# A change to a kernel

A Trainium2 kernel in raw Bass. Each change is traced through the code before it is run; then its result is given, and at the end why.

## The inputs

From the reference program:

~~~python
kernel_name = 'mk_vit_tower_d2_tok_img1024_r4_d8ce14'
~~~

The reference program's inputs, by name, type and shape:

~~~text
x: float32 [16, 3, 96, 96]
L0_tok_W_lin: float32 [256, 768]
L0_tok_b_lin: float32 [256]
L0_tok_class_token: float32 [1, 1, 256]
L0_tok_position_embeddings: float32 [1, 37, 256]
L0_attn_w_q: float32 [256, 1024]
L0_attn_w_k: float32 [256, 1024]
L0_attn_w_v: float32 [256, 1024]
L0_attn_w_o: float32 [1024, 256]
L0_attn_rel_bias_table: float32 [32, 16]
L0_ffn_router_w: float32 [7, 256]
L0_ffn_w_gate: float32 [7, 256, 1024]
L0_ffn_w_up: float32 [7, 256, 1024]
L0_ffn_w_down: float32 [7, 1024, 256]
L0_ffn_sw_gate: float32 [1, 256, 1024]
L0_ffn_sw_up: float32 [1, 256, 1024]
L0_ffn_sw_down: float32 [1, 1024, 256]
L1_attn_W_delta: float32 [256, 256]
L1_attn_b_delta: float32 [256]
L1_attn_W_value: float32 [256, 256]
L1_attn_b_value: float32 [256]
L1_ffn_W_r: float32 [256, 256]
L1_ffn_W_k: float32 [256, 256]
L1_ffn_W_v: float32 [256, 256]
L1_ffn_mu_r: float32 [256]
L1_ffn_mu_k: float32 [256]
~~~

## The kernel

This version passes the check below. Parts that the changes do not touch are left out, as marked.

~~~python
import math
from contextlib import ExitStack
import numpy as np
import concourse.bass as bass
from concourse import mybir
F32 = mybir.dt.float32
F32R = mybir.dt.float32r
ACT = mybir.ActivationFunctionType
ALU = mybir.AluOpType
AX = mybir.AxisListType
P = 128
B = 16
# ... lines 13 to 15 left out
T = NP + 1
N = B * T
D = 256
KD = D // P
FP = 3 * PATCH * PATCH
KF = FP // P
HEADS = 16
DH = 64
# ... lines 24 to 29 stand in the diff
NX = E + 1
C = 2
NC = N // C
BC = B // C
# ... lines 34 to 39 stand in the diff
T2 = 2 * T
RT = 64
QR = RT + T
VR = T2 + T
SC = 8 * T2
SLOTS = 256
ST = SLOTS // P
W1 = KD * HID
BUCKETS = 32
EPS = 1e-5
MC = [(0, 0), (1, 0), (0, 1), (1, 1)]
PB_POS, PB_CLS, PB_BLIN, PB_BD, PB_BV, PB_MUR, PB_MUK, PB_WR = 0, 74, 76, 78, 80, 82, 84, 86
PB = PB_WR + KD * E
CB_ID, CB_TRI, CB_OH = 0, P, P + E * E
CB_R = CB_OH + 100
# ... lines 55 to 60 left out
CB = CB_R + RB
FRONT = 12
BACK = KH * C - FRONT
YROWS = E * SLOTS
def pat(a, off, *dims):
    return bass.AP(a.tensor, a.offset + off, [list(a.ap[0])] + [list(d) for d in dims])
def vit_tower(nc, blocks, par, const, table, w_q, w_k, w_v, w_o, w_gate, w_up, w_down, w_l1, out):
    ctx = ExitStack()
    with ctx:
        def sb(name, cols, dt=F32):
            return ctx.enter_context(nc.sbuf_tensor(name, [P, cols], dt))
        def sem(name):
            return ctx.enter_context(nc.semaphore(name))
        ws = sb("w_stage", 3 * W1)
        vreg = sb("v_region", PAIRS * INNER)
        hT = sb("hT", KD * N)
        xnf = sb("xn_f32", KD * NT)
        xc = sb("x_centred", KD * N)
        sq = sb("x_squared", KD * N)
        rstd = sb("rstd", N)
        eps = sb("eps", 1)
        qb = sb("q_buf", 2 * NT)
        kb = sb("k_buf", 2 * N)
        sreg = sb("s_region", 3072)
        ptb = sb("probs_T", 2 * 592)
        bias = sb("bias_pair", HEADS * T)
        stat = sb("softmax_stats", 3 * 3 * 8)
        pb = sb("params", PB)
        cb = sb("consts", CB)
        tb = sb("bias_table", HEADS)
# ... lines 91 to 93 left out
        wh = sb("w_hi", 3 * W1, F32R)
        wl = sb("w_lo", 3 * W1, F32R)
        cr = sb("c_region", 2 * HP * N, F32R)
# ... lines 97 to 102 stand in the diff
        FB = D + NP * B
        def wlin_s(k):
            return vreg[:, k * FB:k * FB + D]
        def patch_s(k):
# ... lines 107 to 114 stand in the diff
        gh_h, gh_l = cr[:, 0:KH * SLOTS], cr[:, KH * SLOTS:2 * KH * SLOTS]
        G = KD * SLOTS
        r0 = 2 * KH * SLOTS
# ... lines 118 to 120 left out
        r0 += 4 * G
        bh_h, bh_l = cr[:, r0:r0 + BACK * NC], cr[:, r0 + BACK * NC:r0 + 2 * BACK * NC]
        r0 += 2 * BACK * NC
        assert r0 <= 2 * HP * N
# ... lines 125 to 134 left out
        def hot(st, c, n0=0, n1=NC):
            return (xh, xl)[st][:, c * NT + n0:c * NT + n1]
# ... lines 137 to 141 left out
        rcb = cb[:, CB_R:CB]
        comb, count = vreg[:, r1:r1 + 40], vreg[:, r1 + 40:r1 + 41]
        row_f, tok_w = vreg[:, r1 + 41:r1 + 51], vreg[:, r1 + 56:r1 + 66]
        L1AT = (HID // 2, HID + HID // 2, W1 + HID // 2, W1 + HID + HID // 2)
        def last_w(i, k, m):
            o = (L1AT[i] if i < 4 else 2 * W1 + KH // 2 * D) + k * D + m * P
            return ws[:, o:o + P]
        tmp = [vreg[:, o:o + KD * N] for o in [L1W + k * KD * N for k in range(4)] + [0, KD * N]]
        silu_k, prod_k = ptb[:, 2 * NC:4 * NC], sreg[:, 4 * G:4 * G + 2 * NC]
# ... lines 151 to 157 stand in the diff
        assert XT[-1][1] == TT * KD
        LG0, POS0, TOT0 = 0, 48, 88
        def route_bank(t):
            return 7 if t < TA else 6
        count_i = ctx.enter_context(nc.sbuf_tensor("count_i", [P, 1], mybir.dt.int32))
# ... lines 163 to 169 stand in the diff
            "d_zero d_rows d_x1 d_x2 xt_mm xt_ok sel_set pos_mm count_set rows_set acc_ok acc1_ok "
            "g_mm g_silu g_mul g_hi g_lo xg_mm g_xh g_xl g_y y_ok r_scaled mixed spread_mm hot_ok slot_ok yw_hi yw_lo merged "
            "b_mm b_silu b_mul b_hi b_lo b_dn "
            "rt_mm rt_shift rt_exp dve_chain comb_set cb_mm cb_ev "
            "up_lo dn0_hi dn0_lo gu_mm silu_ok gate_mul "
# ... lines 175 to 180 stand in the diff
        HALVES = ("g0", "u0", "g1", "u1")
        PARTS = HALVES + ("dn",)
        d_e = {n: sem(f"d_{n}") for n in PARTS}
        hi_e = {n: sem(f"hi_{n}") for n in PARTS}
        lo_e = {n: sem(f"lo_{n}") for n in PARTS}
        d_y = [sem(f"d_y{i}") for i in range(2)]
        d_back = [sem(f"d_back{t}") for t in range(TT)]
        def bank(k, cols=512, off=0):
            return ps[:, k, off:off + cols]
        def chunk(a, c, width=N):
            return pat(a, c * NC, [width, KD], [1, NC])
        def piece(a, n, rows=KH):
            if n == "dn":
                return a[:, 2 * W1:2 * W1 + rows * D]
            return pat(a[:], (n[0] == "u") * W1 + int(n[1]) * (HID // 2), [HID, KD], [1, HID // 2])
        def tokens(t):
            return min(P, N - t * P)
        def unit(u):
            return (u // KH, u % KH) if u < KH else (1, u - KH + KH * C - FRONT if u < FRONT else u - FRONT)
        def image(half, j, b, a):
            return 8 * half + 4 * j + 2 * b + a
        def tiles8(t):
            return pat(sreg[0:QR, :], (t % 3) * SC, [T2, 8], [1, T])
        def context_of(a, hp, c):
# ... lines 205 to 212 stand in the diff
            if L == 1:
                return bank(6, NC, P * c)
            return bank((4 if L != 2 else 5) + 2 * c, NC)
        def mean_bank(L, c):
            if L == 2:
                return bank(4 + 2 * c, NC)
            return bank(6, NC, P) if L == 1 and c == 1 else bank(2 * c, NC)
        block = ctx.enter_context(nc.Block())
        @block.sync
        def _(sp):
            for k in range(KF):
                r = slice(k * FB, (k + 1) * FB)
                sp.dma_start(vreg[:, r], blocks[:, r]).then_inc(d_patch[k], 16)
            sp.dma_start(pb[:], par).then_inc(s["d_par"], 16)
            sp.dma_start(cb[:], const).then_inc(s["d_const"], 16)
            sp.dma_start(tb[0:BUCKETS, :], table).then_inc(s["d_table"], 16)
            def part(p):
                return ws[:, p * W1:(p + 1) * W1]
            def rows(w, k):
                return w.rearrange("(k p) n -> p k n", p=P)
# ... lines 233 to 250 stand in the diff
                    sp.dma_start(piece(ws, n, rows).rearrange("p (k n) -> p k n", k=rows),
                                 w_down[x].rearrange("(k p) n -> p k n", p=P)[:, 0:rows, :]).then_inc(d_e[n], 16)
                else:
                    w, j = (w_gate if n[0] == "g" else w_up), int(n[1])
                    sp.dma_start(piece(ws, n),
                                 w[x].rearrange("(k p) n -> p k n", p=P)[:, :, j * (HID // 2):(j + 1) * (HID // 2)]
                                 ).then_inc(d_e[n], 16)
            def reload(n, e, rows=KH):
                sp.wait_ge(lo_e[n], e)
                load(n, e, rows)
            sp.wait_ge(w_lo[0], 1)
            sp.wait_ge(s["up_lo"], 3)
            load("g0", 0)
            sp.wait_ge(w_lo[1], 1)
            sp.wait_ge(s["up_lo"], 2)
# ... lines 266 to 268 left out
            sp.wait_ge(w_lo[2], 2)
# ... lines 270 to 273 left out
            sp.wait_ge(s["d_rows"], 16 * 2 * TT)
            sp.dma_start(x_rows[:, 0:G].rearrange("p (s n) -> p s n", s=ST),
                         xrows[0:SLOTS, :].rearrange("(s p) n -> p s n", p=P)).then_inc(s["d_x1"], 16)
            sp.dma_start(x_rows[:, G:E * G].rearrange("p (s n) -> p s n", n=D),
# ... lines 278 to 287 left out
            sp.wait_ge(lo_e["g1"], NX)
            sp.wait_ge(lo_e["u1"], NX)
            sp.dma_start(pat(ws[:], L1AT[0], [HID, 4], [1, KD * D]),
                         w_l1[:, 0:4 * KD * D].rearrange("p (i n) -> p i n", i=4)).then_inc(s["d_l1"], 16)
            reload("dn", NX, KH // 2)
            sp.dma_start(ws[:, 2 * W1 + KH // 2 * D:2 * W1 + KH // 2 * D + KD * D],
                         w_l1[:, 4 * KD * D:L1W]).then_inc(s["d_l1"], 16)
            for c in range(C):
                sp.wait_ge(s["out_ok"] if c else s["out0_ok"], KD)
                sp.dma_start(out.rearrange("(m p) n -> p m n", p=P)[:, :, c * NC:(c + 1) * NC],
                             chunk(tmp[5], c)).then_inc(s["d_out"], 16)
            sp.wait_ge(s["d_out"], 16 * C)
        @block.gpsimd
        def _(pool):
            g = nc.gpsimd
            g.memset(zero[:], 0.0).then_inc(s["const_set"], 1)
            g.memset(ones[:], 1.0 / D).then_inc(s["const_set"], 1)
            g.memset(eps[:], EPS).then_inc(s["const_set"], 1)
            for a in (xnf, xh, xl):
# ... lines 307 to 312 stand in the diff
                                ALU.subtract).then_inc(lo_e[n], 1)
            def down_low(e, rows=KH):
                pool.wait_ge(hi_e["dn"], e + 1)
                g.tensor_tensor(piece(wl, "dn", rows), piece(ws, "dn", rows), piece(wh, "dn", rows).bitcast(F32),
                                ALU.subtract).then_inc(lo_e["dn"], 1)
            for p in (2, 1, 0):
                r = slice(p * W1 + W1 // 2, (p + 1) * W1)
                pool.wait_ge(w_hi[p], 2 if p == 2 else 1)
                if p == 0:
                    pool.wait_ge(s["ln_lo"], 1)
                g.tensor_tensor(wl[:, r], ws[:, r], wh[:, r].bitcast(F32), ALU.subtract).then_inc(s["up_lo"], 1)
            for t in range(2 * HP + 1):
# ... lines 325 to 335 left out
                if 4 <= t < 8:
                    r = slice(2 * W1 + (t - 4) * W1 // 4, 2 * W1 + (t - 3) * W1 // 4)
                    pool.wait_ge(w_hi[2], 3)
                    w = g.tensor_tensor(wl[:, r], ws[:, r], wh[:, r].bitcast(F32), ALU.subtract)
# ... lines 340 to 343 left out
            for k in range(KD):
                if k == 1:
                    pool.wait_ge(s["gate_mul"], 1)
                r = slice(W1 + k * HID + HID // 2, W1 + (k + 1) * HID)
                w = g.tensor_tensor(wl[:, r], ws[:, r], wh[:, r].bitcast(F32), ALU.subtract)
# ... lines 349 to 378 left out
            with pool.Else():
                def dense_expert(e):
# ... lines 381 to 386 left out
                    def low(u):
                        pool.wait_ge(s["hid_hi"], e * 16 + (u + 1 - BACK))
                        g.tensor_tensor(hid_l[:, (u % 4) * NC:(u % 4 + 1) * NC],
                                        wprod_b[:, (u % 2) * NC:(u % 2 + 1) * NC],
                                        hid_h[:, (u % 4) * NC:(u % 4 + 1) * NC].bitcast(F32),
                                        ALU.subtract).then_inc(s["hid_lo"], 1)
# ... lines 393 to 401 left out
                def weighted_expert(e):
                    g.tensor_copy(cbe, cbc[:, bass.ds((e - 1) * N, N)]).then_inc(s["cbe_set"], 1)
# ... lines 404 to 413 left out
            for c in range(C):
# ... lines 415 to 424 left out
        def _(act):
# ... lines 426 to 429 left out
            def w_high(p, n):
                a.activation(wh[:, p * W1:p * W1 + n], ws[:, p * W1:p * W1 + n], ACT.Copy).then_inc(w_hi[p], 1)
            for k in range(FULL, KF):
                act.wait_ge(d_patch[k], 16)
                for o, x, n in ((wh, wlin_s(k), D), (patch_h, patch_s(k), B * NP)):
                    a.activation(o[:, k * n:(k + 1) * n], x, ACT.Copy).then_inc(s["tok_hi"], 1)
            act.wait_ge(d_w[2], 16)
# ... lines 437 to 442 stand in the diff
                act.wait_ge(s["ln_xc"], 2 * L + c + 1)
                a.activation(chunk(sq[:], c), chunk(xc[:], c), ACT.Square).then_inc(s["ln_sq"], 1)
            def root(L, c):
                r = rstd[:, c * NC:(c + 1) * NC]
                act.wait_ge(s["ln_var"], 2 * L + c + 1)
                a.activation(r, var_bank(L, c), ACT.Ln, bias=eps[:, 0:1]).then_inc(s["ln_log"], 1)
                act.wait_ge(s["ln_log"], 2 * L + c + 1)
                a.activation(r, r, ACT.Exp, scale=-0.5).then_inc(s["ln_rs"], 1)
            def high(L, c):
                act.wait_ge(s["ln_xn"], 2 * L + c + 1)
                a.activation(chunk(xh[:], c, NT), chunk(xnf[:], c, NT), ACT.Copy).then_inc(s["ln_hi"], 1)
            def norm(L):
                square(L, 0)
                square(L, 1)
# ... lines 457 to 476 stand in the diff
                if hp >= 2:
                    act.wait_ge(s["sc_mm"], 2 * hp - 2)
                a.activation(qb[:, (hp % 2) * NT + c * NC:(hp % 2) * NT + (c + 1) * NC], bank(qk_bank(n), NC),
                             ACT.Copy).then_inc(s["q_ev"], 1)
            def k_evac(n):
# ... lines 482 to 485 left out
                a.activation(kb[:, (hp % 2) * N + c * NC:(hp % 2) * N + (c + 1) * NC], bank(qk_bank(n) + 1, NC),
                             ACT.Copy).then_inc(s["k_ev"], 1)
# ... lines 488 to 490 left out
            for t in range(2 * HP + 2):
                if t >= 2:
# ... lines 493 to 496 left out
                    a.activation(pat(ptb[0:VR, :], (v % 2) * NC, [T, 8], [1, T]),
                                 pat(ps[0:VR, 2, :], 0, [RT, 8], [1, T]), ACT.Copy).then_inc(s["pt_ev"], 1)
# ... lines 499 to 501 left out
                if t == 3:
                    act.wait_ge(d_w[2], 32)
                    w_high(2, W1)
# ... lines 505 to 513 stand in the diff
                    a.activation(context_of(ctx_h, hp, c), context_banks(), ACT.Copy).then_inc(s["ctx_hi"], 1)
            def piece_high(n, e, rows=KH):
                act.wait_ge(d_e[n], e * 16 + 16)
                a.activation(piece(wh, n, rows), piece(ws, n, rows), ACT.Copy).then_inc(hi_e[n], 1)
            def shared_down_high(i, done):
                h = slice(2 * W1 + i * W1 // 2, 2 * W1 + (i + 1) * W1 // 2)
                act.wait_ge(d_e["dn"], 16)
                a.activation(wh[:, h], ws[:, h], ACT.Copy).then_inc(done, 1)
# ... lines 522 to 525 left out
            high(1, 0)
# ... lines 527 to 536 left out
            def shared_high(u):
# ... lines 538 to 540 left out
                a.activation(hid_h[:, (u % 4) * NC:(u % 4 + 1) * NC], prod_b[:, (u % 2) * NC:(u % 2 + 1) * NC],
                             ACT.Copy).then_inc(s["hid_hi"], 1)
            def tokens_copy(i):
                n0, n1, b, o = XT[i]
                act.wait_ge(s["xt_mm"], i + 1)
                a.activation(xt_f[:, n0 * P:n1 * P], bank(b, (n1 - n0) * P, o), ACT.Copy).then_inc(s["xt_ok"], 1)
# ... lines 547 to 569 left out
            def rows_high(e):
                act.wait_ge(s["xg_mm"], e)
                src = bank(0) if e == 1 else pat(bank(4), SLOTS, [512, KD], [1, SLOTS])
                a.activation(xg(e)[0], src, ACT.Copy).then_inc(s["g_xh"], 1)
# ... lines 574 to 583 left out
            def back_high(i):
                act.wait_ge(s["b_mul"], i + 1)
                a.activation(bh_h[:, i * NC:(i + 1) * NC], prod_k[:, (i % 2) * NC:(i % 2 + 1) * NC],
                             ACT.Copy).then_inc(s["b_hi"], 1)
# ... lines 588 to 599 left out
            def dense_expert(e):
                def high(u):
                    act.wait_ge(s["weighted"], e * 16 + (u - 13))
                    act.wait_ge(s["dn_mm"], e * 16 + (u - 3 - BACK))
                    a.activation(hid_h[:, (u % 4) * NC:(u % 4 + 1) * NC], wprod_b[:, (u % 2) * NC:(u % 2 + 1) * NC],
                                 ACT.Copy).then_inc(s["hid_hi"], 1)
# ... lines 606 to 611 left out
            with act.If(act.value_load(count_i[0:1, 0:1]) <= SLOTS):
                def gathered_expert(e):
# ... lines 614 to 618 left out
                    def high(i):
                        act.wait_ge(s["g_mul"], x * 4 + (i + 1))
                        a.activation(gh_h[:, i * G:(i + 1) * G], prod_g[:, (i % 2) * G:(i % 2 + 1) * G],
                                     ACT.Copy).then_inc(s["g_hi"], 1)
# ... lines 623 to 654 left out
                    a.activation(y_s[:, o:o + D], bank(4, D), ACT.Copy).then_inc(s["y_ok"], 1)
# ... lines 656 to 697 left out
            def deltas(c):
                for m in range(KD):
                    i = KD * c + m
                    act.wait_ge(s["ra_mm"], 4 * c + m + 1)
                    a.activation(tmp[0][:, m * N + c * NC:m * N + (c + 1) * NC], bank(4 + i, NC), ACT.Sigmoid,
                                 bias=pb[:, PB_BD + m:PB_BD + m + 1]).then_inc(s["ra_sig"], 1)
                for m in range(KD):
                    r = slice(m * N + c * NC, m * N + (c + 1) * NC)
                    act.wait_ge(s["ra_sig"], 4 * c + m + 1)
                    a.activation(tmp[2][:, r], tmp[0][:, r], ACT.Copy, scale=-1.0, bias=1.0).then_inc(s["ra_sig"], 1)
            def previous(c):
                act.wait_ge(s["ln_xn"], 8 + 2 * c)
                for m in range(KD):
                    a.activation(pat(tmp[1], m * N + c * NC, [T, BC], [1, T]),
                                 pat(xnf[:], m * XW + c * BC * (T + 1), [T + 1, BC], [1, T]),
                                 ACT.Copy, scale=small[:, 6 + m:7 + m]).then_inc(s["mix_mul"], 1)
# ... lines 714 to 738 left out
        def _(dve):
# ... lines 740 to 747 left out
            def w_low(p, n):
                return sub(wl[:, p * W1:p * W1 + n], ws[:, p * W1:p * W1 + n],
                           wh[:, p * W1:p * W1 + n]).then_inc(w_lo[p], 1)
            for k in range(FULL, KF):
                for j, (o, x, h, n) in enumerate(((wl, wlin_s(k), wh, D), (patch_l, patch_s(k), patch_h, B * NP))):
                    r = slice(k * n, (k + 1) * n)
                    dve.wait_ge(s["tok_hi"], 2 * (k - FULL) + j + 1)
                    sub(o[:, r], x, h[:, r]).then_inc(s["tok_lo"], 1)
# ... lines 756 to 758 left out
            v.tensor_copy(pat(hT[:], 0, [N, KD], [T, B]),
                          pat(small[:], 0, [1, KD], [0, B])).then_inc(s["cls_set"], 1)
            for i, (m, c) in enumerate(MC):
                dve.wait_ge(s["tok_mm"], i + 1)
                v.scalar_tensor_tensor(out=pat(hT[:], m * N + c * NC + 1, [T, BC], [1, NP]),
# ... lines 764 to 766 left out
                                       op0=ALU.add, op1=ALU.add).then_inc(s["h_ready"], 1)
            def centre(L, c):
                dve.wait_ge(s["ln_mean"], 2 * L + c + 1)
                v.tensor_tensor(chunk(xc[:], c), chunk(hT[:], c), pat(mean_bank(L, c), 0, [0, KD], [1, NC]),
                                ALU.subtract).then_inc(s["ln_xc"], 1)
            def normal(L, c):
                dve.wait_ge(s["ln_rs"], 2 * L + c + 1)
                v.tensor_tensor(chunk(xnf[:], c, NT), chunk(xc[:], c), pat(rstd[:], c * NC, [0, KD], [1, NC]),
                                ALU.mult).then_inc(s["ln_xn"], 1)
            def low(L, c):
                dve.wait_ge(s["ln_hi"], 2 * L + c + 1)
                sub(chunk(xl[:], c, NT), chunk(xnf[:], c, NT), chunk(xh[:], c, NT)).then_inc(s["ln_lo"], 1)
# ... lines 779 to 804 stand in the diff
            dve.wait_ge(s["d_bias"], 32)
            dve.wait_ge(s["gap_set"], 2)
            for t in range(2 * HP + 3):
                if t < 2 * HP:
# ... lines 809 to 812 left out
                    v.tensor_tensor(pat(sreg[0:QR, :], (t % 3) * SC, [4 * T2, 2], [T2, 4], [1, T]),
                                    pat(ps[0:QR, 0, :], 0, [512, 2], [T, 4], [1, T]),
                                    pat(bias[0:QR, :], 2 * hp * T, [T, 2], [0, 4], [1, T]),
# ... lines 816 to 824 left out
                if 1 <= t <= 2 * HP:
                    u = t - 1
                    sm, rc = (stat[0:QR, (u % 3) * 24 + 8 * k:(u % 3) * 24 + 8 * k + 8] for k in (1, 2))
                    dve.wait_ge(s["expd"], u + 1)
# ... lines 829 to 837 stand in the diff
            def add_attention(i):
                m, c = MC[i]
                r = slice(m * N + c * NC, m * N + (c + 1) * NC)
                dve.wait_ge(s["wo_mm"], i + 1)
                v.tensor_tensor(hT[:, r], hT[:, r], bank(6 - 2 * c + m, NC), ALU.add).then_inc(s["h_ready"], 1)
            def shared_down_low(i, ready, done):
                h = slice(2 * W1 + i * W1 // 2, 2 * W1 + (i + 1) * W1 // 2)
                dve.wait_ge(ready, 1)
                sub(wl[:, h], ws[:, h], wh[:, h]).then_inc(done, 1)
# ... lines 847 to 852 left out
            normal(1, 0)
            low(1, 0)
# ... lines 855 to 857 left out
            first, held = route[:, 305:347], route[:, 347:354]
# ... lines 859 to 867 left out
            def rank_experts(t0, t1):
                n = t1 - t0
                jj, ee = ([8, n], [0, E], [1, E]), ([8, n], [1, E], [0, E])
                three = ([49, n], [E, E], [1, E])
                r = slice(t0 * E, t1 * E)
                link(v.tensor_tensor(pat(gt, 0, *three), pat(lg, t0 * 8, *jj), pat(lg, t0 * 8, *ee), ALU.is_gt))
                link(v.tensor_tensor(pat(eq, 0, *three), pat(lg, t0 * 8, *jj), pat(lg, t0 * 8, *ee), ALU.is_equal))
                link(v.tensor_tensor(pat(eq, 0, *three), pat(eq, 0, *three),
# ... lines 876 to 972 left out
            def rows_low(e):
                x_h, x_l = xg(e)
                dve.wait_ge(s["g_xh"], e)
                src = bank(0) if e == 1 else pat(bank(4), SLOTS, [512, KD], [1, SLOTS])
                sub(pat(x_l, 0, [SLOTS, KD], [1, SLOTS]), pat(src, 0, [SLOTS, KD], [1, SLOTS]) if e == 1 else src,
                    pat(x_h, 0, [SLOTS, KD], [1, SLOTS])).then_inc(s["g_xl"], 1)
# ... lines 979 to 1014 left out
            with dve.If(dve.value_load(count_i[0:1, 0:1]) <= SLOTS):
# ... lines 1016 to 1031 left out
                def gathered_expert(e):
# ... lines 1033 to 1039 left out
                    def low(i):
                        dve.wait_ge(s["g_hi"], x * 4 + (i + 1))
                        sub(gh_l[:, i * G:(i + 1) * G], prod_g[:, (i % 2) * G:(i % 2 + 1) * G],
                            gh_h[:, i * G:(i + 1) * G]).then_inc(s["g_lo"], 1)
# ... lines 1044 to 1060 left out
                    if final:
                        v.tensor_reduce(slot_w, pat(sq[:], 0, [N, ST], [1, N]), AX.X, ALU.add).then_inc(s["slot_ok"], 1)
# ... lines 1063 to 1067 left out
                    if final:
# ... lines 1069 to 1077 left out
                        sub(piece(wl, "dn", KH // 2), piece(ws, "dn", KH // 2),
                            piece(wh, "dn", KH // 2)).then_inc(lo_e["dn"], 1)
# ... lines 1080 to 1090 left out
                def add_merged(m, c):
                    r = slice(m * N + c * NC, m * N + (c + 1) * NC)
                    v.tensor_tensor(hT[:, r], hT[:, r], bank(4 + 2 * c + m, NC), ALU.add).then_inc(s["h_ready"], 1)
# ... lines 1094 to 1112 left out
            with dve.Else():
# ... lines 1114 to 1127 left out
                with dve.Fori(2, NX) as e:
# ... lines 1129 to 1131 left out
                    sub(piece(wl, "dn"), piece(ws, "dn"), piece(wh, "dn")).then_inc(lo_e["dn"], 1)
# ... lines 1133 to 1161 left out
            def add_states(c):
                for m in range(KD):
                    r = slice(m * N + c * NC, m * N + (c + 1) * NC)
                    v.tensor_tensor(hT[:, r], hT[:, r], tmp[3][:, r], ALU.add).then_inc(s["h_ready"], 1)
# ... lines 1166 to 1213 left out
        def _(pe):
            mm = nc.tensor.matmul
            def three(o, a_h, a_l, b_h, b_l, start, stop):
                mm(o, a_h, b_h, start=start, stop=False)
                mm(o, a_h, b_l, start=False, stop=False)
                return mm(o, a_l, b_h, start=False, stop=stop)
            def keep_clock(n, b=3):
# ... lines 1221 to 1227 stand in the diff
                    mm(bank(4 + i, NPC), wlin_s(k)[:, m * P:(m + 1) * P], patch_s(k)[:, c * NPC:(c + 1) * NPC],
                       start=(k == 0), stop=False)
            for k in range(FULL, KF):
                pe.wait_ge(s["tok_lo"], 2 * (k - FULL) + 2)
                for i, (m, c) in enumerate(MC):
                    w_ = slice(k * D + m * P, k * D + (m + 1) * P)
                    x_ = slice(k * NP * B + c * NPC, k * NP * B + (c + 1) * NPC)
                    w = three(bank(4 + i, NPC), wh[:, w_], wl[:, w_], patch_h[:, x_], patch_l[:, x_],
                              False, k == KF - 1)
                    if k == KF - 1:
                        w.then_inc(s["tok_mm"], 1)
            def mean(L, c):
                pe.wait_ge(s["h_ready"], 4 * L + 2 * c + 2)
                for k in range(KD):
                    w = mm(mean_bank(L, c), ones[:], hT[:, k * N + c * NC:k * N + (c + 1) * NC],
                           start=(k == 0), stop=(k == KD - 1))
                w.then_inc(s["ln_mean"], 1)
            def variance(L, c):
                pe.wait_ge(s["ln_sq"], 2 * L + c + 1)
                for k in range(KD):
# ... lines 1248 to 1269 stand in the diff
                    w = mm(ps[0:VR, v_bank(pair, n), :], xnf[:, k * NT + i * T:k * NT + i * T + VR],
# ... lines 1271 to 1285 stand in the diff
            value_full(0, 0)
# ... lines 1287 to 1298 stand in the diff
                    pe.wait_ge(s["q_ev"] if j == 0 else s["k_ev"], n)
                for k in range(KD):
                    w_ = slice(j * W1 + k * INNER + hp * P, j * W1 + k * INNER + (hp + 1) * P)
                    x_ = slice(k * NT + c * NC, k * NT + (c + 1) * NC)
                    w = three(bank(qk_bank(n) + j, NC), wh[:, w_], wl[:, w_], xh[:, x_], xl[:, x_], k == 0, k == KD - 1)
# ... lines 1304 to 1307 left out
            for c in range(C):
                for j in range(2):
                    project(0, c, j)
            def output(m, c, k0, k1):
                for k in range(k0, k1):
                    w_ = slice(2 * W1 + k * D + m * P, 2 * W1 + k * D + (m + 1) * P)
                    x_ = slice(k * N + c * NC, k * N + (c + 1) * NC)
                    w = three(bank(6 - 2 * c + m, NC), wh[:, w_], wl[:, w_], ctx_h[:, x_], ctx_l[:, x_],
# ... lines 1316 to 1323 stand in the diff
                    pe.wait_ge(s["q_ev"], 2 * hp + 2)
                    pe.wait_ge(s["k_ev"], 2 * hp + 2)
                    if t >= 1:
                        pe.wait_ge(s["sc_ev"], t)
                    for jb in range(4):
                        for a_, hd in ((0, 0), (0, 1), (1, 0), (1, 1)):
                            i = image(half, jb // 2, jb % 2, a_)
                            r = slice(64 * hd, 64 * hd + 64)
                            w = mm(ps[RT * a_:RT * a_ + T, hd, jb * T:(jb + 1) * T],
                                   qb[r, (hp % 2) * NT + i * T:(hp % 2) * NT + (i + 1) * T],
                                   kb[r, (hp % 2) * N + i * T:(hp % 2) * N + (i + 1) * T],
                                   start=True, stop=True)
                    w.then_inc(s["sc_mm"], 1)
# ... lines 1337 to 1345 stand in the diff
                        o = (u % 3) * SC + g * 2 * T2
                        w = nc.tensor.transpose(ps[0:VR, 2, g * 2 * RT:g * 2 * RT + QR],
                                                sreg[0:QR, o:o + VR], ident[0:QR, 0:QR])
                    w.then_inc(s["pt_mm"], 1)
                if t + 2 < 2 * HP:
# ... lines 1351 to 1359 stand in the diff
                    pe.wait_ge(w_lo[2], 2)
                    pe.wait_ge(s["ctx_lo"], 2 * HP - 3 if late else 2 * HP - 7)
                    output(m, 0, *((4, HP - 1) if late else (0, 4)))
                if t >= 2:
# ... lines 1364 to 1367 left out
                    for j, a_ in ((0, 0), (0, 1), (1, 0), (1, 1)):
                        vo = (4 * half + 2 * j + a_) * INNER + hp * P
                        for b, hd in ((0, 0), (0, 1), (1, 0), (1, 1)):
                            po = (u % 2) * NC + (2 * hd + j) * T2 + a_ * T
                            k_ = slice(RT * b, RT * b + T + b * (T2 - RT))
                            w = mm(ps[64 * hd:64 * hd + 64, 4 + b, (2 * j + a_) * T:(2 * j + a_ + 1) * T],
                                   v_all[k_, vo + hd * DH:vo + (hd + 1) * DH],
                                   ptb[k_, po:po + T], start=True, stop=True)
# ... lines 1376 to 1386 left out
            def gate_up(e, u):
# ... lines 1388 to 1391 left out
                for q in range(2):
                    for k in range(KD):
                        w_ = slice(q * W1 + k * HID + j * P, q * W1 + k * HID + (j + 1) * P)
                        x_ = slice(k * NT + c * NC, k * NT + (c + 1) * NC)
                        w = three(bank(2 * (u % 2) + q, NC), wh[:, w_], wl[:, w_], xh[:, x_], xl[:, x_],
                                  k == 0, k == KD - 1)
                w.then_inc(s["gu_mm"], 1)
            def down(e, u, first=False):
# ... lines 1400 to 1403 left out
                for m in range(KD):
                    w_ = slice(2 * W1 + j * D + m * P, 2 * W1 + j * D + (m + 1) * P)
# ... lines 1406 to 1481 left out
            def back_gate_up(i):
                if i >= 2:
                    pe.wait_ge(s["b_mul"], i - 1)
                for q in range(2):
                    for k in range(KD):
                        w_ = slice(q * W1 + k * HID + i * P, q * W1 + k * HID + (i + 1) * P)
# ... lines 1488 to 1491 left out
            def back_down(j):
# ... lines 1493 to 1495 left out
                for m in range(KD):
                    w_ = slice(2 * W1 + j * D + m * P, 2 * W1 + j * D + (m + 1) * P)
# ... lines 1498 to 1524 left out
            def gates(c, w_i):
                pe.wait_ge(s["ln_xn"], 5 + c)
                for m in range(KD):
                    i = KD * c + m
                    full(bank(i + 4 * (w_i == 0), NC), w_i, m, xnf, c * NC, NT).then_inc(s["ra_mm"], 1)
# ... lines 1530 to 1560 left out
            with pe.If(pe.value_load(count_i[0:1, 0:1]) <= SLOTS):
# ... lines 1562 to 1580 left out
                def gathered_expert(e):
                    x = e - 1
                    x_h, x_l = xg(e)
                    def gate_up(i):
# ... lines 1585 to 1588 left out
                        for jj in range(2):
                            j = 2 * i + jj
                            for q in range(2):
                                for k in range(KD):
                                    w_ = slice(q * W1 + k * HID + j * P, q * W1 + k * HID + (j + 1) * P)
# ... lines 1594 to 1597 left out
                    def down(i):
                        pe.wait_ge(s["g_lo"], x * 4 + (i + 1))
                        for j in (2 * i, 2 * i + 1):
                            w_ = slice(2 * W1 + j * D, 2 * W1 + (j + 1) * D)
# ... lines 1602 to 1651 left out
            with pe.Else():
# ... lines 1653 to 1656 left out
                for i in range(KD):
                    mm(bank(4 + i, NC), zero[:], xnf[:, 0:NC], start=True, stop=False)
                for e in range(E):
                    if e >= 2:
                        pe.wait_ge(s["cb_ev"], 2 * (e - 1))
                    for t in range(TT):
                        w = mm(ps[:, 2 * (e % 2) + t // 4, (t % 4) * P:(t % 4 + 1) * P],
# ... lines 1664 to 1668 left out
                for i in range(KD):
                    mm(bank(4 + i, P), zero[:], ident, start=False, stop=True).then_inc(s["moe_mm"], 1)
                half_ready(0, NX)
                pe.wait_ge(s["gate_mul"], NX * 16 - BACK)
                back()
                mean(2, 0)
# ... lines 1675 to 1688 stand in the diff
    p, f, t = np.arange(P), np.float32, np.arange(TT + 1)[None, :]
    return np.concatenate([
        (p[:, None] < p[None, :]).astype(f),
        np.ones((P, P), f),
        (p[:, None] + P * np.arange(TT)[None, :] < N).astype(f),
        np.tile(np.where(t == 0, SLOTS * np.arange(E)[:, None], 0).reshape(1, -1), (P, 1)).astype(f),
        np.tile(np.where(t == 0, 0, 1).repeat(E, 0).reshape(1, -1), (P, 1)).astype(f),
        (p[:, None] + P * np.arange(ST)[None, :]).astype(f)], axis=1)
def kernel(**inputs):
    import concourse.bacc as bacc
    from concourse.bass_utils import run_bass_kernel_spmd
    x = {k: np.asarray(v) for k, v in inputs.items()}
    def tiles(a):
        return np.ascontiguousarray(a.reshape(-1, P, a.shape[-1]).transpose(1, 0, 2).reshape(P, -1))
    im = x["x"].reshape(B, 3, GRID, PATCH, GRID, PATCH).transpose(1, 3, 5, 0, 2, 4).reshape(FP, B * NP)
    cols = np.concatenate([x["L0_tok_position_embeddings"][0].T, x["L0_tok_class_token"][0].T], axis=1)
# ... lines 1705 to 1708 left out
    tri = np.tile((np.arange(E)[None, :] < np.arange(E)[:, None]).astype(np.float32).reshape(1, -1), (P, 1))
    last = [tiles(x[n].T) for n in ("L1_attn_W_delta", "L1_attn_W_value", "L1_ffn_W_r", "L1_ffn_W_k", "L1_ffn_W_v")]
    arrays = {
        "blocks": tiles(np.concatenate([x["L0_tok_W_lin"].T, im], axis=1)),
        "par": np.concatenate(per, axis=1),
        "const": np.concatenate([np.eye(P, dtype=np.float32), tri, bucket_onehot(), routing_constants()], axis=1),
        "table": x["L0_attn_rel_bias_table"],
        "w_q": x["L0_attn_w_q"], "w_k": x["L0_attn_w_k"], "w_v": x["L0_attn_w_v"], "w_o": x["L0_attn_w_o"],
        "w_gate": np.concatenate([x["L0_ffn_sw_gate"], x["L0_ffn_w_gate"]]),
        "w_up": np.concatenate([x["L0_ffn_sw_up"], x["L0_ffn_w_up"]]),
        "w_down": np.concatenate([x["L0_ffn_sw_down"], x["L0_ffn_w_down"]]),
        "w_l1": np.concatenate(last, axis=1),
# ... lines 1721 to 1723 left out
    for name, a in arrays.items():
        a = np.ascontiguousarray(a)
# ... lines 1726 to 1731 left out
~~~

## The check

Each version is built for the chip and then run in the instruction-level simulator with its race detector on. The run must end, and the outputs must be finite and agree with the reference within bounds. A version can fail by a data race, a semaphore race, a deadlock, NaN or inf, wrong values, a read of memory that it has not written, or a refusal by the build. The simulator fills memory that was never written with NaN and refuses most reads of bytes that still belong to an earlier tile.

## Change 1, to the kernel above

~~~diff
--- before.py
+++ after.py
@@ -24,6 +24,7 @@
 INNER = HEADS * DH
 HP = INNER // P
 FULL = 2
+REL = 2 * T - 1
 HID = 1024
 KH = HID // P
 E = 7
@@ -34,6 +35,7 @@
 NPC = BC * NP
 PAIRS = B // 2
 PPC = PAIRS // C
+VG = 3
 NT = 640
 TT = NT // P
 TA = NC // P
@@ -97,6 +99,7 @@
         xh = sb("xn_hi", KD * NT, F32R)
         xl = sb("xn_lo", KD * NT, F32R)
         ps = ctx.enter_context(nc.psum_tensor("ps", [P, 8, 512], F32))
+        brows = nc.dram_tensor("bias_rows", (HEADS, T * REL), F32).ap()
         xrows = nc.dram_tensor("expert_rows", (E * SLOTS, D), F32).ap()
         yrows = nc.dram_tensor("expert_out", (YROWS, D), F32).ap()
         PW = KF * NPC * C
@@ -107,8 +110,16 @@
             return vreg[:, k * FB + D:(k + 1) * FB]
         patch_h, patch_l = cr[:, 0:PW], cr[:, PW:2 * PW]
         v_all = vreg[:, :]
-        def v_half(pair, n):
-            return v_all[0:VR, pair * INNER + n * 512:pair * INNER + (n + 1) * 512]
+        def v_rows(g):
+            return VR if g % VG < 2 else T2
+        def v_half(g, n):
+            c, i = g // VG, g % VG
+            if i == 2:
+                return (sq, xc)[c][0:T2, n * 512:(n + 1) * 512]
+            o = (c * PPC + 3 * i) * INNER + n * 512
+            return v_all[0:VR, o:o + 512]
+        def v_tile(pair, r0):
+            return v_all[r0:r0 + T, pair * INNER:(pair + 1) * INNER]
         ctx_h, ctx_l = cr[:, 0:HP * N], cr[:, HP * N:2 * HP * N]
         HR = 4 * NC
         hid_h, hid_l = cr[:, 0:HR], cr[:, HR:2 * HR]
@@ -151,7 +162,7 @@
         silu_b, prod_b, wprod_b = (sreg[:, k * 2 * NC:(k + 1) * 2 * NC] for k in range(3))
         route = sreg[:, 4 * G + 2 * NC:3072]
         ex, sel = route[:, 0:35], route[:, 265:305]
-        bias_q = ptb[:, 0:HEADS * T]
+        bias_t = ptb[0:HEADS, 0:REL]
         cbe = ptb[:, 0:N]
         ident = cb[:, CB_ID:CB_ID + P]
         XT = [(0, 4, 4, 0), (4, 8, 7, 0), (8, 10, 7, 0)]
@@ -163,7 +174,7 @@
         row_i = ctx.enter_context(nc.sbuf_tensor("row_i", [P, 2 * TT], mybir.dt.uint32))
         s = {n: sem(n) for n in (
             "d_par d_const d_table d_l1 d_out "
-            "const_set pad_set gap_set bias_mm bias_ev d_bias tok_hi tok_lo tok_mm cls_set h_ready "
+            "const_set pad_set gap_set v_pad bias_mm bias_ev d_brows d_bias tok_hi tok_lo tok_mm cls_set h_ready "
             "ln_mean ln_xc ln_sq ln_var ln_log ln_rs ln_xn ln_hi ln_lo "
             "v_mm v_ev_act v_ev_dve q_mm k_mm q_ev k_ev sc_mm sc_ev maxed shifted expd summed recip normed "
             "pt_mm pt_ev ctx_mm ctx_hi ctx_lo wo_mm "
@@ -175,6 +186,7 @@
             "weighted cbe_set hid_hi hid_lo dn_mm moe_mm ra_mm ra_sig "
             "mix_mul mixr_mul mix_ok rk_mm r_sig k_relu k_sq vv_mm gated out_ok out0_ok").split()}
         d_patch = [sem(f"d_patch{i}") for i in range(KF)]
+        d_vm = [sem(f"d_vm{i}") for i in range(C)]
         d_w = [sem(f"d_w{i}") for i in range(3)]
         w_hi = [sem(f"w_hi{i}") for i in range(3)]
         w_lo = [sem(f"w_lo{i}") for i in range(3)]
@@ -205,8 +217,8 @@
             return pat(a, hp * N + c * NC, [4 * T, 2], [2 * T, 2], [1, 2 * T])
         def context_banks():
             return pat(ps[:, 4, :], 0, [2 * T, 2], [512, 2], [1, 2 * T])
-        def v_bank(pair, n):
-            return 2 * (pair % 2) + n if pair < PPC else 2 + n
+        def v_bank(g, n):
+            return 2 * (g % 2) + n if g < VG else 2 + n
         def qk_bank(n):
             return 4 if n == 1 else 6
         def var_bank(L, c):
@@ -233,18 +245,37 @@
             sp.dma_start(part(2).rearrange("p (k n) -> p k n", k=KD), rows(w_v, KD)).then_inc(d_w[2], 16)
             sp.dma_start(part(1).rearrange("p (k n) -> p k n", k=KD), rows(w_k, KD)).then_inc(d_w[1], 16)
             sp.dma_start(part(0).rearrange("p (k n) -> p k n", k=KD), rows(w_q, KD)).then_inc(d_w[0], 16)
+            sp.wait_ge(s["bias_ev"], 1)
+            sp.dma_start(brows.rearrange("h (q r) -> h q r", r=REL),
+                         pat(bias_t, 0, [0, T], [1, REL])).then_inc(s["d_brows"], 16)
+            sp.wait_ge(s["d_brows"], 16)
+            sp.wait_ge(s["gap_set"], 1)
+            for b2 in range(2):
+                sp.dma_start(bias[b2 * RT:b2 * RT + T, :].rearrange("q (h k) -> q h k", k=T),
+                             bass.AP(brows.tensor, brows.offset + T - 1, [[REL - 1, T], [T * REL, HEADS], [1, T]])
+                             ).then_inc(s["d_bias"], 16)
             sp.wait_ge(w_lo[2], 1)
             sp.wait_ge(s["up_lo"], 1)
             sp.wait_ge(s["v_mm"], 1)
             sp.dma_start(part(2).rearrange("p (k n) -> p k n", k=HP), rows(w_o, HP)).then_inc(d_w[2], 16)
-            sp.wait_ge(s["bias_ev"], 2)
-            sp.wait_ge(s["gap_set"], 1)
-            for b2 in range(2):
-                sp.dma_start(bias[b2 * RT:b2 * RT + T, :], bias_q[0:T, :]).then_inc(s["d_bias"], 16)
+            def move_values(c):
+                p = c * PPC
+                for i in range(2):
+                    sp.wait_ge(s["v_ev_act"], VG * c + i + 1)
+                    sp.wait_ge(s["v_ev_dve"], VG * c + i + 1)
+                    sp.dma_start(v_tile(p + 1 + i, T2 * i), v_tile(p + 3 * i, T)).then_inc(d_vm[c], 16)
+                sp.wait_ge(s["v_ev_act"], VG * c + VG)
+                sp.wait_ge(s["v_ev_dve"], VG * c + VG)
+                for i in range(2):
+                    sp.dma_start(v_tile(p + 1 + i, T2 * (1 - i)),
+                                 (sq, xc)[c][i * T:(i + 1) * T, 0:INNER]).then_inc(d_vm[c], 16)
+            move_values(0)
             sp.dma_start(xrows[0:E * SLOTS, :].rearrange("(p r) n -> p (r n)", p=P).rearrange("p (a b) -> p a b", b=P),
                          pat(zero[:], 0, [0, E * SLOTS * D // P // P], [1, P])).then_inc(s["d_zero"], 16)
             sp.dma_start(yrows[YROWS - SLOTS:YROWS, :].rearrange("(p r) n -> p (r n)", p=P).rearrange("p (a b) -> p a b", b=P),
                          pat(zero[:], 0, [0, SLOTS * D // P // P], [1, P])).then_inc(s["d_zero"], 16)
+            sp.wait_ge(s["v_pad"], 2)
+            move_values(1)
             def load(n, e, rows=KH):
                 x = e % NX
                 if n == "dn":
@@ -307,6 +338,8 @@
                 g.memset(pat(a[:], N, [NT, KD], [1, NT - N]).bitcast(F32), 0.0).then_inc(s["pad_set"], 1)
             g.memset(bias[0:QR, :], 0.0).then_inc(s["gap_set"], 1)
             g.memset(sreg[0:QR, 0:3 * SC], 0.0).then_inc(s["gap_set"], 1)
+            for pair in (PPC + 1, PPC + 2):
+                g.memset(v_all[0:VR, pair * INNER:(pair + 1) * INNER], 0.0).then_inc(s["v_pad"], 1)
             def half_low(n, e):
                 pool.wait_ge(hi_e[n], e + 1)
                 g.tensor_tensor(piece(wl, n), piece(ws, n), piece(wh, n).bitcast(F32),
@@ -437,6 +470,8 @@
             for k in range(KD):
                 r = slice(2 * W1 + k * INNER, 2 * W1 + (k + 1) * INNER)
                 a.activation(wh[:, r], ws[:, r], ACT.Copy).then_inc(w_hi[2], 1)
+            act.wait_ge(d_w[1], 16)
+            w_high(1, W1)
             def preload(func, j):
                 a.activation(small[:, 8 + j:9 + j], eps[:, 0:1], func)
             def square(L, c):
@@ -457,20 +492,18 @@
                 root(L, 0)
                 root(L, 1)
                 high(L, 0)
-                act.wait_ge(d_w[1], 16)
-                w_high(1, W1)
-                high(L, 1)
                 act.wait_ge(d_w[0], 16)
                 act.wait_ge(s["tok_mm"], 4)
                 w_high(0, W1)
+                high(L, 1)
             act.wait_ge(s["const_set"], 3)
             act.wait_ge(s["pad_set"], 3)
             norm(0)
-            def v_evac(pair):
-                act.wait_ge(s["v_mm"], 2 * pair + 1)
-                a.activation(v_half(pair, 0), ps[0:VR, v_bank(pair, 0), :], ACT.Copy).then_inc(s["v_ev_act"], 1)
-            for pair in range(PPC):
-                v_evac(pair)
+            def v_evac(g):
+                act.wait_ge(s["v_mm"], 2 * g + 1)
+                a.activation(v_half(g, 0), ps[0:v_rows(g), v_bank(g, 0), :], ACT.Copy).then_inc(s["v_ev_act"], 1)
+            for g in range(VG):
+                v_evac(g)
             def q_evac(n):
                 hp, c = n // 2, n % 2
                 act.wait_ge(s["q_mm"], n + 1)
@@ -505,9 +538,11 @@
                 if t < 2 * HP:
                     act.wait_ge(s["shifted"], t + 1)
                     a.activation(tiles8(t), tiles8(t), ACT.Exp).then_inc(s["expd"], 1)
-                if t < 2:
-                    v_evac(PPC + 2 * t)
-                    v_evac(PPC + 2 * t + 1)
+                if t == 0:
+                    v_evac(VG)
+                    v_evac(VG + 1)
+                if t == 1:
+                    v_evac(VG + 2)
                 if t >= 2:
                     act.wait_ge(s["ctx_mm"], v + 1)
                     hp, c = v // 2, v % 2
@@ -779,26 +814,25 @@
             def norm(L):
                 centre(L, 0)
                 centre(L, 1)
+                dve.wait_ge(s["bias_mm"], 1)
+                v.tensor_copy(bias_t, bank(5, REL)[0:HEADS, :]).then_inc(s["bias_ev"], 1)
                 dve.wait_ge(w_hi[2], 1)
                 w_low(2, INNER)
-                for c in range(C):
-                    normal(L, c)
-                    low(L, c)
-                    if L == 0 and c == 0:
-                        dve.wait_ge(s["bias_mm"], 1)
-                        v.tensor_copy(pat(bias_q[0:T, :], 0, [T, HEADS], [1, 32]),
-                                      pat(ps[0:T, 5, :], 0, [1, HEADS], [HEADS, 32])).then_inc(s["bias_ev"], 1)
-                        v.tensor_copy(pat(bias_q[0:T, :], 32, [T, HEADS], [1, T - 32]),
-                                      pat(ps[0:T, 7, :], 0, [1, HEADS], [HEADS, T - 32])).then_inc(s["bias_ev"], 1)
+                normal(L, 0)
+                low(L, 0)
+                normal(L, 1)
             norm(0)
-            for p in (1, 0):
-                dve.wait_ge(w_hi[p], 1)
-                w_low(p, W1 // 2)
-            def v_evac(pair):
-                dve.wait_ge(s["v_mm"], 2 * pair + 2)
-                v.tensor_copy(v_half(pair, 1), ps[0:VR, v_bank(pair, 1), :]).then_inc(s["v_ev_dve"], 1)
-            for pair in range(PPC):
-                v_evac(pair)
+            def v_evac(g):
+                dve.wait_ge(s["v_mm"], 2 * g + 2)
+                v.tensor_copy(v_half(g, 1), ps[0:v_rows(g), v_bank(g, 1), :]).then_inc(s["v_ev_dve"], 1)
+            v_evac(0)
+            low(0, 1)
+            v_evac(1)
+            dve.wait_ge(w_hi[1], 1)
+            w_low(1, W1 // 2)
+            dve.wait_ge(w_hi[0], 1)
+            w_low(0, W1 // 2)
+            v_evac(2)
             dve.wait_ge(s["d_const"], 16)
             v.memset(sel, 0.0).then_inc(s["sel_set"], 1)
             dve.wait_ge(s["sel_set"], 1)
@@ -829,9 +863,11 @@
                     v.tensor_reduce(sm, tiles8(u), AX.X, ALU.add).then_inc(s["summed"], 1)
                     dve.wait_ge(s["summed"], u + 1)
                     v.reciprocal(rc, sm).then_inc(s["recip"], 1)
-                if t < 2:
-                    v_evac(PPC + 2 * t)
-                    v_evac(PPC + 2 * t + 1)
+                if t == 0:
+                    v_evac(VG)
+                    v_evac(VG + 1)
+                if t == 1:
+                    v_evac(VG + 2)
             def piece_low(n, e):
                 dve.wait_ge(hi_e[n], e + 1)
                 sub(piece(wl, n), piece(ws, n), piece(wh, n)).then_inc(lo_e[n], 1)
@@ -1221,7 +1257,7 @@
                 for _ in range(n):
                     mm(bank(b, P), zero[:], zero[:], start=True, stop=True)
             pe.wait_ge(s["const_set"], 1)
-            keep_clock(5)
+            keep_clock(9)
             for k in range(FULL):
                 pe.wait_ge(d_patch[k], 16)
                 for i, (m, c) in enumerate(MC):
@@ -1248,22 +1284,16 @@
                     w = mm(var_bank(L, c), ones[:], sq[:, k * N + c * NC:k * N + (c + 1) * NC],
                            start=(k == 0), stop=(k == KD - 1))
                 w.then_inc(s["ln_var"], 1)
-            def bias_columns(k0, k1):
-                for k in range(k0, k1):
-                    lhs = cb[0:BUCKETS, CB_OH + T - 1 - k:CB_OH + 2 * T - 1 - k]
-                    w = mm(ps[0:T, 5 + 2 * (k // 32), (k % 32) * HEADS:(k % 32 + 1) * HEADS], lhs, tb[0:BUCKETS, :],
-                           start=True, stop=True)
-                return w
             pe.wait_ge(s["const_set"], 3)
             pe.wait_ge(s["cls_set"], 1)
             mean(0, 0)
             mean(0, 1)
             pe.wait_ge(s["d_const"], 16)
             pe.wait_ge(s["d_table"], 16)
-            bias_columns(0, 16)
+            mm(ps[0:HEADS, 5, 0:REL], tb[0:BUCKETS, :], cb[0:BUCKETS, CB_OH:CB_OH + REL],
+               start=True, stop=True).then_inc(s["bias_mm"], 1)
             variance(0, 0)
             variance(0, 1)
-            bias_columns(16, T).then_inc(s["bias_mm"], 1)
             def value_full(pair, n):
                 i = pair // 2 * 4 + pair % 2
                 for k in range(KD):
@@ -1271,15 +1301,15 @@
                            ws[:, 2 * W1 + k * INNER + n * 512:2 * W1 + k * INNER + (n + 1) * 512],
                            start=(k == 0), stop=(k == KD - 1))
                 w.then_inc(s["v_mm"], 1)
-            def value(pair, n):
-                held = 2 if pair < PPC else 1
-                if pair not in (0, 1):
-                    pe.wait_ge(s["v_ev_act"] if n == 0 else s["v_ev_dve"], pair - held + 1)
-                i = pair // 2 * 4 + pair % 2
+            def value(g, n):
+                if g >= 2:
+                    held = 2 if g < VG else 1
+                    pe.wait_ge(s["v_ev_act"] if n == 0 else s["v_ev_dve"], g - held + 1)
+                o = (g // VG * 8 + (0, 5, 3)[g % VG]) * T
                 for k in range(KD):
-                    x_h, x_l = (x[:, k * NT + i * T:k * NT + i * T + VR] for x in (xh, xl))
+                    x_h, x_l = (x[:, k * NT + o:k * NT + o + v_rows(g)] for x in (xh, xl))
                     w_ = slice(2 * W1 + k * INNER + n * 512, 2 * W1 + k * INNER + (n + 1) * 512)
-                    w = three(ps[0:VR, v_bank(pair, n), :], x_h, x_l, wh[:, w_], wl[:, w_], k == 0, k == KD - 1)
+                    w = three(ps[0:v_rows(g), v_bank(g, n), :], x_h, x_l, wh[:, w_], wl[:, w_], k == 0, k == KD - 1)
                 w.then_inc(s["v_mm"], 1)
             pe.wait_ge(d_w[2], 16)
             pe.wait_ge(s["ln_xn"], 1)
@@ -1287,12 +1317,12 @@
             pe.wait_ge(w_lo[2], 1)
             pe.wait_ge(s["up_lo"], 1)
             pe.wait_ge(s["ln_lo"], 1)
-            for pair in range(PPC):
+            for g in range(VG):
                 for n in range(2):
-                    if pair + n > 0:
-                        value(pair, n)
+                    if g + n > 0:
+                        value(g, n)
             pe.wait_ge(s["ln_lo"], 2)
-            pe.wait_ge(s["bias_ev"], 2)
+            pe.wait_ge(s["bias_ev"], 1)
             def project(hp, c, j):
                 n = 2 * hp + c
                 if n >= 2:
@@ -1316,8 +1346,8 @@
                               k == 0, k == HP - 1)
                 if k1 == HP:
                     w.then_inc(s["wo_mm"], 1)
-            pe.wait_ge(s["v_ev_act"], PPC)
-            pe.wait_ge(s["v_ev_dve"], PPC)
+            pe.wait_ge(s["v_ev_act"], VG)
+            pe.wait_ge(s["v_ev_dve"], VG)
             for t in range(2 * HP + 2):
                 if t < 2 * HP:
                     hp, half = t // 2, t % 2
@@ -1337,9 +1367,10 @@
                 if t >= 2:
                     u = t - 2
                     pe.wait_ge(s["normed"], u + 1)
-                    if u == 0:
-                        pe.wait_ge(s["v_ev_act"], PAIRS)
-                        pe.wait_ge(s["v_ev_dve"], PAIRS)
+                    if u < C:
+                        pe.wait_ge(s["v_ev_act"], C * VG)
+                        pe.wait_ge(s["v_ev_dve"], C * VG)
+                        pe.wait_ge(d_vm[u], 64)
                     if u >= 1:
                         pe.wait_ge(s["pt_ev"], u)
                     for g in range(4):
@@ -1351,9 +1382,9 @@
                     project(t // 2 + 1, t % 2, 0)
                     project(t // 2 + 1, t % 2, 1)
                     if t < 2:
-                        for pair in (PPC + 2 * t, PPC + 2 * t + 1):
+                        for g in ((VG, VG + 1), (VG + 2,))[t]:
                             for n in range(2):
-                                value(pair, n)
+                                value(g, n)
                 else:
                     m, late = t % 2, t >= 2 * HP
                     pe.wait_ge(s["q_ev"] if m == 0 else s["k_ev"], 2 * HP)
@@ -1675,14 +1706,14 @@
                 variance(2, 0)
                 last_layer()
 def bucket_onehot():
-    rp = 36 - np.arange(100)
+    rp = np.arange(100) - (T - 1)
     half, exact = BUCKETS // 2, BUCKETS // 4
     a = np.abs(rp)
     far = exact + (np.log(np.maximum(a, 1).astype(np.float32) / np.float32(exact))
                    / np.float32(math.log(128 / exact)) * np.float32(half - exact)).astype(np.int32)
     bucket = (rp > 0) * half + np.where(a < exact, a, np.minimum(far, half - 1))
     oh = np.zeros((P, 100), np.float32)
-    for j in range(73):
+    for j in range(REL):
         oh[bucket[j], j] = 1.0
     return oh
 def routing_constants():
~~~

### Trace

1. The diff, hunk by hunk.
 - Constants REL and VG = 3; new DRAM tensor `brows` (16 x T·REL).
 - `v_half` is re-indexed by group; `v_rows` and `v_tile` are new; `sq`/`xc` become staging.
 - `bias_q` becomes `bias_t = ptb[0:HEADS, 0:REL]`.
 - New semaphores: v_pad, d_brows, d_vm[0..1]. `v_bank` takes g.
 - SP: bias through DRAM moves ahead of the w_o load; `move_values(0/1)` is added.
 - Pool: two memsets on `v_all`.
 - ACT: `w_high(1)` goes before the norm, `high(L,1)` after `w_high(0)`, and evacuation is by group.
 - DVE: bias copy moved; low(0,1), v_evac and w_low reordered.
 - PE: nine clock matmuls, one bias matmul, group values, d_vm waits.
 - Host: one-hot direction reversed.

2. Numbers. `rp = 36 - ...` and 73 columns give T = 37, so NP = 36, N = 592, NC = 296, T2 = 74, VR = 111, PAIRS = 8, PPC = 4. FP = 3·PATCH² must be a multiple of 128, and 2·PW = 1152·KF must fit `cr` (9472 columns), so PATCH = 16 and KF = 6. FB = 832, so the blocks fill vreg columns 0..4991.

3. Does the grouping cover the images that the context reads? The reader takes pair 4·half+2j+a with images 8·half+4j+a (rows 0..36) and that plus 2 (rows 74..110). For half 0 the pairs are (0,2), (1,3), (4,6), (5,7). Group offsets (0,5,3)·T give g0 images 0,1,2 into pair 0, g1 images 5,6,7 into pair 3 (`c * PPC + 3 * i`), and g2 images 3,4 into `sq`. Moves: pair 1 row 0 from pair 0 row 37 (image 1); pair 2 row 74 from pair 3 row 37 (image 6); pair 1 row 74 from stage rows 0..36 (image 3); pair 2 row 0 from stage rows 37..73 (image 4). All correct. For c = 1 the same holds shifted by 8 images into pairs 4..7 and `xc`; the token columns reach 481+111 = 592 = N.

4. Are rows 64..73 of pairs 1, 2, 5, 6 safe? The slice `RT * b, RT * b + T + b * (T2 - RT)` reads 64..110 for b = 1, and no move writes 64..73. The probabilities there come from the zeroed gap of `sreg`, so the value only has to be finite. Pairs 1, 2 (columns 1024..3071) hold block data on all partitions. Pairs 5, 6 (5120..7167) lie beyond 4991; the pool memset of rows 0:VR covers them. `sp.wait_ge(s["v_pad"], 2)` precedes `move_values(1)`, and PE waits on d_vm[1], so memset, DMA and matmul are chained. The memset is also disjoint from the unordered block DMAs.

5. Could a move read early, or d_vm fire early? The first two moves wait for counts VG·c+1 and VG·c+2 on both engines, the stage moves for VG·c+3. Four DMAs of 16 make 64, and PE waits for 64, the full total, so partial fills from several DMAs cannot satisfy it; this is what the Trainium skill's DMA page requires. At u = 0 the reader uses half 0 with d_vm[0], at u = 1 half 1 with d_vm[1]. Each d_vm wait precedes the context matmuls of the same t.

6. Is staging in `sq` and `xc` free? `sq` was last read by variance(0,*); ACT waited ln_var 2 in root, and DVE waited ln_rs 2. `xc` was last read by normal(0,1) and by the squares; ACT waits ln_xn 2 in `high(L, 1)` before any v_evac. The next writers, centre(1) and square(1), hang on PE mean(1), which follows output projections issued after the d_vm waits. Width 1024 fits 1184. Closed.

7. PSUM. Groups 0, 1, 2 use banks 0/1, 2/3, 0/1. value(2,0) waits v_ev_act 1 and value(2,1) waits v_ev_dve 1. Groups 3, 4, 5 use banks 2/3, waiting for 3, 4, 5. Scores use banks 0/1 after v_ev = VG; transposes use bank 2 after C·VG = 6. Bias uses bank 5 after mean(0,1), whose h_ready 4 means the token banks were drained; project(0,1,1) writes bank 5 after `bias_ev` 1. No two engines meet in one bank on these lines.

8. Deadlock walk. v_mm counts: full 1, then 2..6 for groups 0..2, and 7..12 in the loop. DVE: centres, bias copy, w_low(2), normal(0,0), low(0,0), normal(0,1), v_evac(0) (v_mm 2), low(0,1) (ln_hi 2). ACT reaches high(0,1) with ln_xn 2, d_w[0] and tok_mm 4, none of which needs v_evac. v_evac(1) needs v_mm 4; PE gets there without any v_ev. The w_low calls need w_hi, already issued on ACT. v_evac(2) needs v_mm 6, which needs only v_ev 1. The projects need low halves that DVE produces before v_evac(2) or that pool produces. Nothing closes a cycle.

9. Loop: at t = 0 PE emits scores, then value(3) and value(4); ACT and DVE evacuate 3, then 4, and value(4) waits for count 4. At t = 1 value(5) waits for 5. At t = 2 PE waits for 6, and both engines evacuate group 5 at their t = 1. SP needs bias_ev, d_brows, gap_set, w_lo[2], up_lo, v_mm 1 and then v_ev counts; none depends on a later SP load. ACT's t == 3 wait for d_w[2] 32 is fed by w_o, issued before the moves.

10. Bias arithmetic. The matmul has K = 32, M = 16, 73 columns: out[h, r] = table[bucket(r-36), h]. The DRAM row repeats 37 times at pitch 73. The read at 36 + 72q + 2701h + k equals 2701h + 73q + (36 - q + k), so rp = k - q. The old columns T-1-k+q with rp = 36 - j give k - q as well. Largest index 43179 < 43216. d_brows orders the DRAM write before the read.

11. Could `bias_t` in `ptb` be overwritten while SP reads it? The first ACT write of ptb follows pt_mm, hence normed, hence the scores on DVE after `d_bias` 32, which SP issued after d_brows 16. Closed. The bias memset precedes through gap_set 1, the first of two in-order pool increments; the same wait covers `zero` for the d_zero DMAs.

12. Early `w_high(1, W1)` writes wh columns 2048..4095, while token weights occupy at most 1536. Part 0 keeps its tok_mm 4 wait. The w_o load overwrites ws part 2 after w_hi/w_lo, pool and value_full have read it. All engine operands start at partition 0; only DMAs start at 37 or 74, which is legal for them.

13. Left out: the waits inside some loop bodies; the increments that feed them keep their counts. The riskiest new access is the context read of moved rows, closed by `pe.wait_ge(d_vm[u], 64)`; next is the unwritten strip, closed by the v_pad memsets. No fault stands, so a pass is forecast.

Verdict before the run: it passes the check (chance of passing: 88 in 100).

### Result

The version passed the check.

## Why change 1 passed

A near version failed with a data race:

~~~text
RaceCondition: Serialization hazard (Pool instruction with Q7 core 4 writing SBUF partitions 64-79 then Pool instruction with Q7 core 0 writing SBUF partitions 64-79): the earlier instruction is Pool instruction #12 and engine Pool is only synchronized with Pool instructions through #4 when the current instruction issues; two Q7 cores both reading, or both writing, the same 16 SBUF partitions at the same time can corrupt data and hang the Pool engine (seen on trn2 hardware). Make the Pool engine wait for the earlier instruction's completion before it issues the current one.
Earlier instruction:
[cut]
~~~

From that version to this one:

~~~diff
--- before.py
+++ after.py
@@ -340,5 +340,5 @@
             g.memset(sreg[0:QR, 0:3 * SC], 0.0).then_inc(s["gap_set"], 1)
             for pair in (PPC + 1, PPC + 2):
-                g.memset(v_all[RT:VR, pair * INNER:(pair + 1) * INNER], 0.0).then_inc(s["v_pad"], 1)
+                g.memset(v_all[0:VR, pair * INNER:(pair + 1) * INNER], 0.0).then_inc(s["v_pad"], 1)
             def half_low(n, e):
                 pool.wait_ge(hi_e[n], e + 1)
~~~

The place most likely to break was the padding memset on Pool. The message gives the deciding rule: two Q7 cores both writing the same 16 partitions, with no wait for the earlier instruction, is a hazard. Cores are counted from the operand's start partition.

The near version wrote `v_all[RT:VR, ...]`. With RT = 64 and VR = 111, core 0 gets partitions 64-79. The memsets just before it, on `bias[0:QR, :]` and `sreg[0:QR, 0:3 * SC]`, start at 0, so their core 4 writes 64-79. The message says exactly that: core 4, then core 0, with Pool synchronized only through #4. The pair is likely the `sreg` memset (#12) and the first padding memset. They touch different buffers; the shared partitions are the conflict.

`v_all[0:VR, ...]` keeps core 4 on 64-79 in both, so each core follows its own earlier work. The wider write is harmless. Pairs 5 and 6 receive values only by `move_values(1)`, which waits for `v_pad` 2, and no group evacuates into them. The memset is still needed: no move writes rows 64..73 there, and the context matmul reads 64..110.

On a chip. No chip run of this version is shown, and a pass in the simulator leaves that open.

The trace in hindsight. The forecast was right, but no step tested which Q7 core serves which partition, the risk the near run exposed. Step 4 came closest: it showed the strip must be written, noted "the pool memset of rows 0:VR" and closed its ordering against the moves.

Step 12 is false in "All engine operands start at partition 0": the context matmul reads `k_` from 64 when b = 1, and `qb[r, ...]` starts at 64 when hd = 1. For the new Pool memsets, start 0 is true, and it is what protects them.

The pass settles the simulated doubts over staging, d_vm counts and the bias layout. Steps 6, 8, 9 and 11 rested partly on left-out lines, as step 13 in part admits.

To carry over. When a change adds a Pool compute instruction beside others with no wait between, compare start partitions: a different start can put another Q7 core on the same 16 partitions even when the buffers are disjoint.
